# A change to a kernel

A Trainium2 kernel in raw Bass. Each change is traced through the code before it is run; then its result is given, and at the end why.

## The inputs

From the reference program:

~~~python
kernel_name = 'mk_macaron_d1_jaxref_r4_0ed17a'
~~~

The reference program's inputs, by name, type and shape:

~~~text
L0_attn_x: float32 [4, 1024, 512]
L0_attn_W_in: float32 [2048, 512]
L0_attn_conv_w: float32 [1024, 4]
L0_attn_conv_b: float32 [1024]
L0_attn_Wx: float32 [160, 1024]
L0_attn_dt_ln_w: float32 [128]
L0_attn_b_ln_w: float32 [16]
L0_attn_c_ln_w: float32 [16]
L0_attn_Wdt: float32 [1024, 128]
L0_attn_dt_bias: float32 [1024]
L0_attn_A: float32 [1024, 16]
L0_attn_D: float32 [1024]
L0_attn_Wout: float32 [512, 1024]
L0_ffn_gate_w: float32 [1408, 512]
L0_ffn_up_w: float32 [1408, 512]
L0_ffn_down_w: float32 [512, 1408]
L0_ffn_gate_s: float32 [1408]
L0_ffn_up_s: float32 [1408]
L0_ffn_down_s: float32 [512]
~~~

## The kernel

This version passes the check below. Parts that the changes do not touch are left out, as marked.

~~~python
from contextlib import ExitStack
import numpy as np
import concourse.bass as bass
from concourse import mybir
P = 128
TC = 512
NCH = 8
H = 512
NI = 8
N = 16
J = 11
R = 128
HALO = 3
SLOTS = 3
LO = "pool"
DWELL = 12.0
LAG = 3
T0 = "act"
DSUB = "pool"
TADD = "pool"
PMUL = "dve"
NT = 2
RANK = {"z": {}, "l": dict(pe=0, act=0, dve=0, pool=0), "c": dict(act=1, dve=1, pool=1),
        "m": dict(pe=1, act=1, dve=1, pool=1), "d": dict(act=2, dve=2, pool=2),
        "t": dict(pe=0, dve=3, act=3), "s": dict(act=4, dve=4, pool=4)}
GU, DN, WIN, WO = 0, 2 * J, 3 * J, 3 * J + 16
NPIECE = 3 * J + 16 + 8
EPS = 1e-5
F32 = mybir.dt.float32
F32R = mybir.dt.float32r
ALU = mybir.AluOpType
ACT = mybir.ActivationFunctionType
C_GS, C_US, C_DS, C_CW, C_CB, C_DTB, C_D, C_A = 0, 11, 22, 26, 58, 66, 74, 82
C_TLN = 210
NCONST = 211
class Counter:
    def __init__(self, handle):
        self.handle = handle
        self.n = 0
    def up(self, by):
        self.n += by
        return (self, self.n)
def span(eng, n, block):
    if eng == "pe":
        return 0.107 if block else max(n, 64) / 2400.0
    if eng == "act":
        return 0.22 + n / 1200.0
    if eng == "dve":
        return 0.12 + n / 960.0
    return 0.12 + n / 460.0
class Thread:
    def __init__(self, rank, streams, counter, name, engines):
        self.rank = rank
        self.streams = streams
        self.c = {e: counter(f"{name}_{e}") for e in engines}
    def put(self, eng, key, waits, fn, sem, time, table=None):
        waits = [w for w in waits if w is not None]
        self.streams.setdefault((eng, key), (self.rank, []))[1].append((waits, fn, sem, time, table))
    def op(self, eng, fn, *waits, n=TC, table=None):
        done = self.c[eng].up(1)
        self.put(eng, id(self), waits, fn, (self.c[eng], 1), span(eng, n, False), table)
        return done
    def matmul(self, fn, *waits, n=TC, block=False, last=False):
        done = self.c["pe"].up(1) if last else None
        self.put("pe", id(self), waits, fn, (self.c["pe"], 1) if last else None, span("pe", n, block))
        return done
    def dma(self, counter, out, in_, *waits):
        done = counter.up(16)
        size = 4
        for d in out.shape:
            size *= d
        self.put("sp", id(counter), waits, lambda e: e.dma_start(out, in_), (counter, 16), size / 370e3)
        return done
# ... lines 74 to 77 left out
    table = [None]
    switched = [0.0]
    dma = [0.0]
# ... lines 81 to 137 left out
def play(eng, items, passed):
    for waits, fn, sem, _ in items:
        for counter, value in waits:
            if passed.get(counter, 0) < value:
                passed[counter] = value
                eng.wait_ge(counter.handle, value)
        ins = fn(eng)
        if sem is not None:
            ins.then_inc(sem[0].handle, sem[1])
def macaron(nc, x_in, wp_in, wx_in, wdt_in, const_in, lnw_in, ds_in, ident_in, out):
    ctx = ExitStack()
    with ctx:
        def sb(name, shape, dt=F32):
            return ctx.enter_context(nc.sbuf_tensor(name, shape, dt))
        counters = []
        def counter(name):
            counters.append(Counter(ctx.enter_context(nc.semaphore(name))))
            return counters[-1]
        def dram(name, shape, dt=F32):
            return nc.dram_tensor(name, shape, dt).ap()
        wsp = dram("wsp", [NPIECE, P, 2, 512])
        xn_d = [dram(f"xn{s}_d", [NCH * TC, H]) for s in range(3)]
        x2_d = dram("x2_d", [NCH * TC, H])
        x3_d = dram("x3_d", [NCH * TC, H])
        u_d = dram("u_d", [NCH, NI, P, TC])
        sg_d = dram("sg_d", [NCH, NI, P, TC])
        xd_d = dram("xd_d", [NCH, NI, P, TC])
        dl_d = dram("dl_d", [NCH, NI, P, TC])
        du_d = dram("du_d", [NCH, NI, P, TC])
# ... lines 167 to 169 left out
        wxs = sb("wxs", [P, 2, NI, R + 2 * N], F32R)
        wdts = sb("wdts", [P, 2, NI * P], F32R)
        xnb = sb("xnb", [P, 4, H])
# ... lines 173 to 177 left out
        tb = sb("tb", [P, 8, TC])
        hb = sb("hb", [P, 2, TC + 4])
        ssb = sb("ssb", [P, 4, R + 2 * N])
        ssq = sb("ssq", [P, 4, 3])
        rr = sb("rr", [P, 4, 3])
        bn = sb("bn", [P, 4, 32])
        bT = sb("bT", [P, P])
        st = sb("st", [P, 4, 6])
        mv = sb("mv", [P, 4, 2])
        ve = sb("ve", [P, 4])
        rs = sb("rs", [P, 4])
        mhalf = sb("mhalf", [P, 12])
        hsave = sb("hsave", [P, NI, 4])
        cst = sb("cst", [P, NCONST])
        csh = sb("csh", [P, 11 + 11 + 4 + 40])
        lnw = sb("lnw", [P, 2 * N])
        ident = sb("ident", [P, P])
        losum = sb("losum", [P, WIN])
        lored = sb("lored", [P, 4])
        flag = sb("flag", [1, 1])
        tsn = sb("tsn", [P, TC])
        sp3 = sb("sp3", [P, 3, TC])
        dls = sb("dls", [P, 4, TC])
        dus = sb("dus", [P, 4, TC])
        bring = sb("bring", [P, 2, TC])
        sbuf = sb("sbuf", [P, 3, 4, TC])
        acc = sb("acc", [P, 4, 512])
        dsb = sb("dsb", [P, H])
        carry = sb("carry", [P, N, NI])
        cT = sb("cT", [P, 4, 4, N])
        pm = [ctx.enter_context(nc.psum_tensor(f"pm{i}", [P, 512], F32)) for i in range(6 - NT)]
        pa = [ctx.enter_context(nc.psum_tensor(f"pa{i}", [P, 512], F32)) for i in range(2)]
        pt = [ctx.enter_context(nc.psum_tensor(f"pt{i}", [P, 512], F32)) for i in range(NT)]
        streams = {}
        ENG = ("act", "dve", "pool", "pe")
        Z = Thread(RANK["z"], streams, counter, "z", ENG)
        M = Thread(RANK["m"], streams, counter, "m", ENG)
        L = Thread(RANK["l"], streams, counter, "l", ENG)
        D = Thread(RANK["d"], streams, counter, "d", ENG)
        S = Thread(RANK["s"], streams, counter, "s", ENG)
        T = Thread(RANK["t"], streams, counter, "t", ENG)
        C = Thread(RANK["c"], streams, counter, "c", ENG)
        threads = (Z, M, L, D, S, T, C)
        def ld(name, n=1):
            return [counter(f"{name}{i}") for i in range(n)]
        l_const, l_w, l_wst = ld("l_const"), ld("l_w", SLOTS), ld("l_wst", 4)
        l_xn, l_x, st_x, st_xn = ld("l_xn")[0], ld("l_x")[0], ld("st_x")[0], ld("st_xn")[0]
        st_u, st_g, st_dl, l_u = ld("st_u", 2), ld("st_g", 2), ld("st_dl")[0], ld("l_u", 2)
        st_b, l_y, l_g = ld("st_b")[0], ld("l_y", 4), ld("l_g", 3)
        l_dl, l_du, l_b, st_y = ld("l_dl", 4), ld("l_du", 4), ld("l_b", 2), ld("st_y", 2)
        st_xd, l_xd, l_ud, st_du = ld("st_xd", 3), ld("l_xd")[0], ld("l_ud")[0], ld("st_du")[0]
        stores = []
        def col(i, n=1):
            return cst[:, i:i + n]
        H_GS, H_US, H_DS, H_CW, H_CB = 0, 11, 22, 26, 58
        hc = lambda i: csh[:, i:i + 1]
        c0 = l_const[0]
        for dst, src in ((cst[:, :], const_in), (ident[:, :], ident_in),
                         (lnw[:, :], lnw_in.broadcast_to([P, 2 * N])), (dsb[:, :], ds_in.broadcast_to([P, H]))):
            t_const = Z.dma(c0, dst, src)
        t_half = Z.op("pool", lambda e: e.memset(mhalf[:, :], -0.5))
        t_bn0 = Z.op("pool", lambda e: e.memset(bn[:, :, :], 0.0))
        t_h1 = Z.op("dve", lambda e: e.tensor_scalar(csh[:, 0:11], col(C_GS, 11), 0.5, None, ALU.mult), t_const)
        Z.op("dve", lambda e: e.tensor_tensor(csh[:, 11:22], csh[:, 0:11], col(C_US, 11), ALU.mult), t_h1)
        t_dsb = Z.op("dve", lambda e: e.tensor_scalar(dsb[:, :], dsb[:, :], 0.5, None, ALU.mult))
        t_csh = Z.op("dve", lambda e: e.tensor_scalar(csh[:, 22:66], col(C_DS, 44), 0.5, None, ALU.mult))
        stage_w = tb[:, :, :].rearrange("p a n -> p (a n)")
        t_wx = Z.dma(ld("l_wx")[0], stage_w[:, 0:NI * 160], wx_in)
        t_wd = Z.dma(ld("l_wd")[0], stage_w[:, 2048:3072], wdt_in)
        t_wd2 = Z.op("dve", lambda e: e.tensor_scalar(stage_w[:, 2048:3072], stage_w[:, 2048:3072],
                                                      col(C_TLN), None, ALU.mult), t_wd)
        wxv = wxs[:, :, :, :].rearrange("p a k n -> p a (k n)")
        t_a = Z.op("act", lambda e: e.activation(wxv[:, 0, :], stage_w[:, 0:NI * 160], ACT.Copy), t_wx)
        t_b = Z.op("act", lambda e: e.activation(wdts[:, 0, :], stage_w[:, 2048:3072], ACT.Copy), t_wd2)
        t_wxsplit = Z.op("dve", lambda e: e.tensor_tensor(wxv[:, 1, :], stage_w[:, 0:NI * 160], wxv[:, 0, :],
                                              ALU.subtract), t_a)
        t_wsplit = Z.op("dve", lambda e: e.tensor_tensor(wdts[:, 1, :], stage_w[:, 2048:3072],
                                                         wdts[:, 0, :], ALU.subtract), t_b)
        raw_free, part_free, piece_ready = [None] * 4, [()] * 4, {}
        l_raw, st_p, st_q = ld("l_raw", 4), ld("st_p", 4), ld("st_q", 4)
        parts = sbuf[:, 1:3, :, :].rearrange("p a (b c) n -> p (a b) c n", c=2)
        def split_pieces(lo, hi, first):
            raw_tok = {}
            def load_raw(n):
                raw_tok[n] = Z.dma(l_raw[n % 4], sbuf[:, 0, n % 4, :], wp_in[n], raw_free[n % 4])
            for n in range(lo, min(lo + 3, hi)):
                load_raw(n)
            t_sum = None
            for n in range(lo, hi):
                r = n % 4
                if n + 3 < hi:
                    load_raw(n + 3)
                t_hi = Z.op("act", lambda e, r=r: e.activation(
                    parts[:, r, 0, :].bitcast(F32R), sbuf[:, 0, r, :], ACT.Copy), raw_tok[n], *part_free[r])
                if first:
                    t_sum = Z.op("dve", lambda e, r=r, n=n: e.scalar_tensor_tensor(
                        parts[:, r, 1, :], sbuf[:, 0, r, :], 1.0, parts[:, r, 0, :],
                        ALU.mult, ALU.not_equal, accum_out=losum[:, n:n + 1]), t_hi)
                    t_lo = t_sum
                else:
                    t_lo = Z.op("dve", lambda e, r=r: e.tensor_tensor(
                        parts[:, r, 1, :].bitcast(F32R), sbuf[:, 0, r, :], parts[:, r, 0, :].bitcast(F32R),
                        ALU.subtract), t_hi)
                raw_free[r] = t_lo
                if first:
                    t_hs = Z.dma(st_p[r], wsp[n, :, 0, :], parts[:, r, 0, :], t_hi)
                    piece_ready[n] = t_hs
                    part_free[r] = (t_hs, t_sum)
                else:
                    t_s = piece_ready[n] = Z.dma(st_q[r], wsp[n], parts[:, r, :, :], t_lo)
                    part_free[r] = (t_s,)
            return t_sum
        t_sum = split_pieces(0, WIN, True)
        t = Z.op("dve", lambda e: e.tensor_reduce(lored[:, 0:1], losum[:, :], mybir.AxisListType.X, ALU.add),
                 t_sum, n=WIN)
        t = Z.op("dve", lambda e: e.tensor_scalar(lored[:, 1:2], lored[:, 0:1], 0.0, None, ALU.is_gt), t, n=1)
        t_one = Z.op("pool", lambda e: e.memset(lored[:, 2:3], 1.0), n=1)
        t = Z.matmul(lambda e: e.matmul(pm[0][0:1, 0:1], lored[:, 1:2], lored[:, 2:3], start=True, stop=True),
                     t, t_one, n=1, last=True)
        t_flag = Z.op("dve", lambda e: e.tensor_copy(flag[:, :], pm[0][0:1, 0:1]), t, n=1)
        def build(light):
# ... lines 299 to 302 left out
            def ring_load():
                k = ring_pos[0]
                if k < len(plan):
                    ring_pos[0] += 1
                    s = k % SLOTS
                    n, form = plan[k]
                    if form == "both":
                        dst, src, w = wring[:, s, :, :], wsp[n], (piece_ready[n],)
                    elif form == "pair":
                        dst = wring[:, s, :, :]
                        src, w = wsp[n:n + 2, :, 0, :].rearrange("a p n -> p a n"), (piece_ready[n], piece_ready[n + 1])
                    else:
                        dst, src, w = wring[:, s, 0, :], wsp[n, :, 0, :], (piece_ready[n],)
                    ring_tok[k] = M.dma(l_w[s], dst.bitcast(F32), src, t_slot_free[s], *w)
            def piece(n):
                k = ring_pos[1]
                assert plan[k][0] == n, (k, plan[k], n)
                while ring_pos[0] < min(k + SLOTS, len(plan)):
                    if ring_pos[0] >= SLOTS and ring_pos[0] - SLOTS >= k:
                        break
                    ring_load()
                ring_pos[1] += 1
                return k % SLOTS, ring_tok[k]
            def release(slot, tok):
                t_slot_free[slot] = tok
            bank_n = [0]
            bank_free = [()] * (6 - NT)
            def bank():
                b = bank_n[0] % (6 - NT)
                bank_n[0] += 1
                return b, bank_free[b]
            PARTS = ((0, 0), (0, 1), (1, 0))
            HALF = ((0, 0), (0, 1))
            def mm(b, lhs, rhs, nk, n, waits, pairs=PARTS):
                total = len(pairs) * nk
                i = 0
                for pw, px in pairs:
                    for k in range(nk):
                        i += 1
                        f = lambda e, pw=pw, px=px, k=k, first=(i == 1), end=(i == total): e.matmul(
                            pm[b][:, 0:n], lhs(pw, k), rhs(px, k), start=first, stop=end)
                        t = M.matmul(f, *(waits if i == 1 else ()), n=n, last=(i == total))
                return t
            def turn(b, blocks, waits):
                for i, (dst, src) in enumerate(blocks):
                    f = lambda e, dst=dst, src=src: e.matmul(dst, src, ident[:, :], is_transpose=True,
                                                             start=True, stop=True)
                    w = tuple(waits) if i == 0 else ()
                    t = M.matmul(f, *w, block=True, last=(i == len(blocks) - 1))
                return t
            free = {"tb0": (t_wxsplit, t_wsplit), "tb4": (t_wxsplit, t_wsplit)}
            def freed(name):
                return free.get(name, ())
            def split(b_or_src, hi, lo, t_src, hi_eng="act", lo_eng="dve", waits=()):
                t_hi = M.op(hi_eng, lambda e: e.activation(hi, b_or_src, ACT.Copy), t_src, *waits)
                t_lo = M.op(lo_eng, lambda e: e.tensor_tensor(lo, b_or_src, hi, ALU.subtract), t_hi)
                return t_hi, t_lo
            def load_xn(s, c, ready):
                src = xn_d[s][c * TC:(c + 1) * TC, :].rearrange("(t p) h -> p t h", p=P)
                return M.dma(l_xn, xnb[:, :, :], src, *freed("xnb"), *ready)
            def make_xT(t_in):
                toks = []
                for k in range(4):
                    b, w = bank()
                    t = turn(b, [(pm[b][:, t * P:(t + 1) * P], xnb[:, t, k * P:(k + 1) * P])
                                 for t in range(4)], (t_in, *w))
                    t_hi, t_lo = split(pm[b][:, :], xT[:, 0, k, :], xT[:, 1, k, :], t, waits=freed("xT"))
                    bank_free[b] = (t_hi, t_lo)
                    toks += [t_hi, t_lo]
                free["xnb"] = (t,)
                return tuple(toks[-2:])
            ln_out = {}
            x_ready = {}
            def stats(tt, t_x):
                t = L.op("dve", lambda e: e.bn_stats(st[:, tt, :], tb[:, 4 + tt, :]), t_x)
                return L.op("dve", lambda e: e.bn_aggr(mv[:, tt, :], st[:, tt, :]), t, n=16)
            def normalise(s, c, t_mv):
                t = L.op("dve", lambda e: e.tensor_scalar(ve[:, :], mv[:, :, 1], EPS, None, ALU.add), t_mv, n=16)
                t = L.op("pool", lambda e: e.tensor_tensor(rs[:, :], ve[:, :], mhalf[:, 0:4], ALU.pow), t, n=900)
                for tt in range(4):
                    t_xn = L.op("dve", lambda e, tt=tt: e.tensor_scalar(
                        tb[:, tt, :], tb[:, 4 + tt, :], mv[:, tt, 0:1], rs[:, tt:tt + 1],
                        ALU.subtract, ALU.mult), t, *freed("tb0"), n=TC // 2)
                dst = xn_d[s][c * TC:(c + 1) * TC, :].rearrange("(t p) h -> p t h", p=P)
                ln_out[s, c] = L.dma(st_xn, dst, tb[:, 0:4, :], t_xn)
                free["tb0"] = (ln_out[s, c],)
                free["tb4"] = free.get("tb4", ()) + (t_xn,)
            def pre_norm(c):
                t = M.dma(l_x, tb[:, 4:8, :], x_in[c * TC:(c + 1) * TC, :].rearrange("(t p) h -> p t h", p=P),
                          *freed("tb4"))
                for tt in range(4):
                    t_mv = stats(tt, t)
                free["tb4"] = ()
                normalise(0, c, t_mv)
            def tail(nk, first_piece, scale, t_act, x_src, x_dst, s, c, last_out=False):
                t_x = M.dma(l_x, tb[:, 4:8, :], x_src[c * TC:(c + 1) * TC, :].rearrange("(t p) h -> p t h", p=P),
                            *freed("tb4"), *x_ready.get((id(x_src), c), ()))
                one = light and nk == J
                pairs = HALF if one else PARTS
                banks = [bank() for tt in range(4)]
                for k in range(nk):
                    half = k % 2 if one else 0
                    if half == 0:
                        slot, t_w = piece(first_piece + k)
                    for tt in range(4):
                        b, w = banks[tt]
                        for pw, px in pairs:
                            i, end = (pw, px) == (0, 0), (pw, px) == pairs[-1]
                            f = lambda e, b=b, pw=pw + half, px=px, k=k, tt=tt, slot=slot, start=(i and k == 0), stop=(end and k == nk - 1): e.matmul(
                                pm[b][:, :], act[:, px, k, tt * P:(tt + 1) * P], wring[:, slot, pw, :],
                                start=start, stop=stop)
                            ws = ((t_w, *t_act[k]) if i and tt == 0 else ()) + (tuple(w) if i and k == 0 else ())
                            last = end and (tt == 3 or k == nk - 1)
                            t = M.matmul(f, *ws, last=last)
                            if last and k == nk - 1:
                                banks[tt] = (b, t)
                    if half == 1 or not one or k == nk - 1:
                        release(slot, t)
                free["act"] = (t,)
                for tt in range(4):
                    b, t = banks[tt]
                    if scale is None:
                        t_o = M.op("dve", lambda e, b=b, tt=tt: e.tensor_tensor(
                            tb[:, tt, :], pm[b][:, :], dsb[:, :], ALU.mult), t, *freed("tb0"))
                        t_r = M.op(TADD, lambda e, tt=tt: e.tensor_tensor(
                            tb[:, 4 + tt, :], tb[:, tt, :], tb[:, 4 + tt, :], ALU.add), t_o, t_x)
                    else:
                        t_r = t_o = M.op("dve", lambda e, b=b, tt=tt: e.scalar_tensor_tensor(
                            tb[:, 4 + tt, :], pm[b][:, :], scale, tb[:, 4 + tt, :], ALU.mult, ALU.add), t, t_x)
                    bank_free[b] = (t_o,)
                    if not last_out:
                        t_mv = stats(tt, t_r)
                if scale is None:
                    free["tb0"] = (t_r,)
                t_s = M.dma(st_x, x_dst[c * TC:(c + 1) * TC, :].rearrange("(t p) h -> p t h", p=P),
                            tb[:, 4:8, :], t_r)
                x_ready[id(x_dst), c] = (t_s,)
                free["tb4"] = (t_s,)
                if last_out:
                    stores.append(t_s)
                else:
                    normalise(s, c, t_mv)
            def ffn(first, c):
                s_in, s_out = (0, 1) if first else (2, None)
                t_xT = make_xT(xn_tok.pop((s_in, c)))
                prefetch()
                a_tok = []
                for j in range(J):
                    r, q = j % 3, j % 2
                    slot, t_w = piece(GU + 2 * j)
                    b, w = bank()
                    t = gemm(b, slot, t_w, w, t_xT, 0 if light else None)
                    t_th = M.op("act", lambda e, b=b, q=q, j=j: e.activation(
                        th[:, q, :], pm[b][:, :], ACT.Tanh, scale=hc(H_GS + j)), t, *freed(("th", q)), table="tanh")
                    t_a = M.op("dve", lambda e, b=b, r=r, q=q: e.scalar_tensor_tensor(
                        aa[:, r, :], th[:, q, :], 1.0, pm[b][:, :], ALU.add, ALU.mult), t_th, *freed(("aa", r)))
                    free["th", q] = (t_a,)
                    bank_free[b] = (t_a,)
                    if not light:
                        slot, t_w = piece(GU + 2 * j + 1)
                    b, w = bank()
                    t = gemm(b, slot, t_w, w, t_xT, 1 if light else None)
                    t_h = M.op("dve", lambda e, b=b, r=r, j=j: e.scalar_tensor_tensor(
                        hd[:, r, :], aa[:, r, :], hc(H_US + j), pm[b][:, :], ALU.mult, ALU.mult),
                        t, t_a, *freed(("hd", r)))
                    free["aa", r] = (t_h,)
                    bank_free[b] = (t_h,)
                    t_hi, t_lo = split(hd[:, r, :], act[:, 0, j, :], act[:, 1, j, :], t_h, lo_eng=LO, waits=freed("act"))
                    free["hd", r] = (t_hi, t_lo)
                    a_tok.append((t_hi, t_lo))
                free["xT"] = (t,)
                if first:
                    tail(J, DN, None, a_tok, x_in, x2_d, 1, c)
                else:
                    tail(J, DN, None, a_tok, x3_d, out, None, c, last_out=True)
            def gemm(b, slot, t_w, w, t_xT, half=None):
                t = mm(b, lambda p, k: wring[:, slot, p if half is None else half, k * P:(k + 1) * P],
                       lambda p, k: xT[:, p, k, :], 4, TC, (t_w, *w, *t_xT), PARTS if half is None else HALF)
                if half != 0:
                    release(slot, t)
                return t
# ... lines 484 to 486 left out
            def prep_in(c):
# ... lines 488 to 491 left out
                for i in range(NI):
# ... lines 493 to 531 left out
                    t_g = M.op("dve", lambda e, b=b, r=r: e.scalar_tensor_tensor(
                        hd[:, 2, :], th[:, 1, :], 1.0, pm[b][:, :], ALU.add, ALU.mult), t_th, *freed(("hd", 2)))
                    free["th", 1] = (t_g,)
                    bank_free[b] = (t_g,)
                    t_st = M.dma(st_g[1], sg_d[c, i], hd[:, 2, :], t_g)
                    g_tok.append(t_st)
                    free["hd", 2] = (t_st,)
                free["xT"] = (t,)
                for tt in range(4):
                    b, w = bank()
                    t = mm(b, lambda p, k, tt=tt: act[:, p, k, tt * P:(tt + 1) * P],
                           lambda p, k: wxs[:, p, k, :], NI, R + 2 * N, (*w, t_hi, t_lo))
                    t_s = M.op("act", lambda e, b=b, tt=tt: e.activation(
                        ssb[:, tt, :], pm[b][:, 0:R + 2 * N], ACT.Copy), t, *freed("ssb"), n=160)
                    t_q = None
                    for a, (lo, hi_) in enumerate(((0, R), (R, R + N), (R + N, R + 2 * N))):
                        t_q = M.op("act", lambda e, b=b, tt=tt, a=a, lo=lo, hi_=hi_: e.activation(
                            pm[b][:, lo:hi_], pm[b][:, lo:hi_], ACT.Square,
                            accum_out=ssq[:, tt, a:a + 1]), t_s, *freed("ssq"), n=150)
                    bank_free[b] = (t_q,)
                free["act"] = (t,)
                t1 = L.op("dve", lambda e: e.tensor_scalar(rr[:, :, 0:1], ssq[:, :, 0:1], 1.0 / R, EPS,
                                                           ALU.mult, ALU.add), t_q, *freed("rr"), n=4)
                t2 = L.op("dve", lambda e: e.tensor_scalar(rr[:, :, 1:3], ssq[:, :, 1:3], 1.0 / N, EPS,
                                                           ALU.mult, ALU.add), t_q, n=8)
                free["ssq"] = (t2,)
                t_rr = L.op("pool", lambda e: e.tensor_tensor(
                    rr[:, :, :].rearrange("p a b -> p (a b)"), rr[:, :, :].rearrange("p a b -> p (a b)"),
                    mhalf[:, :], ALU.pow), t1, t2, n=900)
                for tt in range(4):
                    L.op("dve", lambda e, tt=tt: e.tensor_scalar(
                        tsn[:, tt * P:(tt + 1) * P], ssb[:, tt, 0:R], rr[:, tt, 0:1], None, ALU.mult),
                        t_rr, *freed("tsn"), n=R)
                    L.op("dve", lambda e, tt=tt: e.scalar_tensor_tensor(
                        bn[:, tt, 0:N], ssb[:, tt, R:R + N], rr[:, tt, 1:2], lnw[:, 0:N], ALU.mult, ALU.mult),
                        *freed("bn"), n=N)
                    t_ct = L.op("dve", lambda e, tt=tt: e.scalar_tensor_tensor(
                        cT[:, c % 4, tt, :], ssb[:, tt, R + N:R + 2 * N], rr[:, tt, 2:3], lnw[:, N:2 * N],
                        ALU.mult, ALU.mult), *cT_free.get(c % 4, ()), n=N)
                free["rr"] = free["ssb"] = (t_ct,)
                halves[c] = (t_ct, u_tok)
                post_ready[c] = (u_tok, g_tok)
            def prep_dt(c):
                t_ct, u_tok = halves.pop(c)
                b, w = bank()
                t = turn(b, [(pm[b][:, tt * P:(tt + 1) * P], tsn[:, tt * P:(tt + 1) * P]) for tt in range(4)],
                         (t_ct, *w))
                free["tsn"] = (t,)
                t_hi, t_lo = split(pm[b][:, :], act[:, 0, NI, :], act[:, 1, NI, :], t, waits=freed("act"))
                bank_free[b] = (t_hi, t_lo)
                b, w = bank()
                t = turn(b, [(pm[b][:, 0:P], bn[:, :, :].rearrange("p a b -> p (a b)"))], w)
                free["bn"] = (t,)
                t_bt = M.op("act", lambda e, b=b: e.activation(bT[:, :], pm[b][:, 0:P], ACT.Copy),
                            t, *freed("bT"), n=P)
                bank_free[b] = (t_bt,)
                for tt in range(4):
                    t_bs = M.dma(st_b, b_d[c, :, tt * P:(tt + 1) * P], bT[32 * tt:32 * tt + N, :], t_bt)
                free["bT"] = (t_bs,)
                x_tok = []
                for i in range(NI):
                    r = i % 3
                    b, w = bank()
                    t = mm(b, lambda p, k, i=i: wdts[:, p, i * P:(i + 1) * P], lambda p, k: act[:, p, NI, :],
                           1, TC, (*w, t_hi, t_lo))
                    t_x = M.op("act", lambda e, b=b, r=r, i=i: e.activation(
                        hd[:, r, :], pm[b][:, :], ACT.Identity, bias=col(C_DTB + i)), t, *freed(("hd", r)))
                    bank_free[b] = (t_x,)
                    t_st = M.dma(st_xd[r], xd_d[c, i], hd[:, r, :], t_x)
                    x_tok.append(t_st)
                    free["hd", r] = (t_st,)
                free["act"] = free["act"] + (t,)
                X_, E_, W_ = (sp3[:, a, :] for a in range(3))
                d_tok = []
                for i in range(NI):
                    t_x = D.dma(l_xd, X_, xd_d[c, i], x_tok[i], *freed("spX"))
                    t_e = D.op("act", lambda e: e.activation(E_, X_, ACT.Abs), t_x, *freed("spE"))
                    t_e = D.op("act", lambda e: e.activation(E_, E_, ACT.Exp, scale=-1.0), t_e)
                    t_w = D.op("act", lambda e: e.activation(W_, E_, ACT.Identity, bias=1.0), t_e, *freed("spW"))
                    t_q = D.op("dve", lambda e: e.scalar_tensor_tensor(
                        W_, W_, 1.0, E_, ALU.subtract, ALU.subtract), t_w)
                    t_l = D.op("act", lambda e: e.activation(E_, E_, ACT.Ln, bias=1.0), t_q, table="ln")
                    t_l = D.op(DSUB, lambda e: e.tensor_tensor(E_, E_, W_, ALU.subtract), t_l)
                    t_u = D.dma(l_ud, W_, u_d[c, i], u_tok[i], t_l)
                    t_d = D.op("dve", lambda e: e.scalar_tensor_tensor(
                        X_, X_, 0.0, E_, ALU.max, ALU.add), t_l)
                    free["spE"] = (t_d,)
                    t_du = D.op("pool", lambda e: e.tensor_tensor(W_, X_, W_, ALU.mult), t_d, t_u)
                    t_s1 = D.dma(st_dl, dl_d[c, i], X_, t_d)
                    t_s2 = D.dma(st_du, du_d[c, i], W_, t_du)
                    free["spX"] = (t_s1, t_du)
                    free["spW"] = (t_s2,)
                    d_tok.append((t_s1, t_s2))
                scan_ready[c] = (d_tok, t_bs, t_ct)
            def post(c):
                u_tok, g_tok = post_ready[c]
                y_tok = y_ready[c]
                a_tok = []
                for i in range(NI):
                    r, q, v = i % 3, i % 2, i % 4
                    w0 = freed("tb0") if i < 4 else ()
                    ysl = tb[:, v, :].rearrange("p (t n) -> p t n", t=4)
                    t_y = M.dma(l_y[v], ysl, y_d[c * TC:(c + 1) * TC, i * P:(i + 1) * P].rearrange(
                        "(t p) n -> p t n", p=P), y_tok[i // 4], *w0, *freed(("yb", v)))
                    t_u = M.dma(l_u[q], th[:, q, :], u_d[c, i], u_tok[i], *freed(("th", q)))
                    t_g = M.dma(l_g[r], aa[:, r, :], sg_d[c, i], g_tok[i], *freed(("aa", r)))
                    b, w = bank()
                    t = turn(b, [(pm[b][:, tt * P:(tt + 1) * P], ysl[:, tt, :]) for tt in range(4)], (t_y, *w))
                    free["yb", v] = (t,)
                    t_m = M.op("dve", lambda e, b=b, q=q, r=r, i=i: e.scalar_tensor_tensor(
                        hd[:, r, :], th[:, q, :], col(C_D + i), pm[b][:, :], ALU.mult, ALU.add),
                        t, t_u, *freed(("hd", r)))
                    bank_free[b] = (t_m,)
                    free["th", q] = (t_m,)
                    t_h = M.op(PMUL, lambda e, r=r: e.tensor_tensor(
                        hd[:, r, :], hd[:, r, :], aa[:, r, :], ALU.mult), t_m, t_g)
                    free["aa", r] = (t_h,)
                    t_hi, t_lo = split(hd[:, r, :], act[:, 0, i, :], act[:, 1, i, :], t_h, lo_eng=LO, waits=freed("act"))
                    free["hd", r] = (t_hi, t_lo)
                    a_tok.append((t_hi, t_lo))
                free["tb0"] = freed("tb0") + (t,)
                for v in range(4):
                    free["yb", v] = ()
                tail(NI, WO, 0.5, a_tok, x2_d, x3_d, 2, c)
# ... lines 656 to 658 left out
            def sf(name):
                return sfree.get(name, ())
# ... lines 661 to 663 left out
            def scan(c):
# ... lines 665 to 668 left out
                def load_d(ig, k):
                    dl_tok[ig, k] = S.dma(l_dl[k], dls[:, k, :], dl_d[c, 4 * ig + k], d_tok[4 * ig + k][0],
                                          *sf(("dl", k)))
                def load_u(ig, k):
                    du_tok[ig, k] = S.dma(l_du[k], dus[:, k, :], du_d[c, 4 * ig + k], d_tok[4 * ig + k][1],
                                          *sf("du"))
                def load_b(g):
                    s2 = (g0 + g) % 2
                    b_tok[g] = S.dma(l_b[s2], bring[:, s2, :], b_d[c, g % N:g % N + 1, :].broadcast_to([P, TC]),
                                     t_b, *sf(("b", s2)))
# ... lines 679 to 682 left out
                for g in range(2 * N):
# ... lines 684 to 720 left out
                    for tt in range(4):
# ... lines 722 to 738 left out
                        t_a = T.op(T0 if n == 0 else "dve", f, t_t, t_ct, *w)
                        sfree["accw", ig, tt] = (t_a,)
                        sfree["pt", pb] = (t_a,)
                    sfree["sb", s3] = (t_t, t_c)
                    if n == N - 1:
                        t_s = T.dma(st_y[ig], y_d[c * TC:(c + 1) * TC, ig * 512:(ig + 1) * 512].rearrange(
                            "(t p) n -> p t n", p=P), acc[:, :, :], t_a)
                        sfree["acc"] = (t_s,)
                        y_ready.setdefault(c, []).append(t_s)
                cT_free[c % 4] = (t_a,)
                turn_no[0] += 2 * N
            hs_tok = [None] * NI
            xn_tok = {}
            order = []
            for c in range(NCH + LAG):
                m = [("ffn1", c), ("post", c - LAG), ("prep_in", c), ("ffn2", c - LAG), ("prep_dt", c)]
                order += [(kind, k) for kind, k in m if 0 <= k < NCH]
            for kind, c in order:
                if kind[:3] == "ffn":
                    if light:
                        plan.extend((GU + 2 * j, "pair") for j in range(J))
# ... lines 760 to 769 left out
            KIND = dict(ffn1=0, prep_in=1, ffn2=2)
            want = [(KIND[k], c) for k, c in order if k in KIND]
            def prefetch():
                at[0] += 1
                if at[0] < len(want) and want[at[0]] in ln_out:
                    xn_tok[want[at[0]]] = load_xn(*want[at[0]], (ln_out[want[at[0]]],))
            def need_xn(key):
                if key not in xn_tok:
                    xn_tok[key] = load_xn(*key, (ln_out[key],))
            for c in range(NCH):
                pre_norm(c)
            if not light:
                split_pieces(0, WIN, False)
            split_pieces(WIN, NPIECE, False)
            for i in range(3):
                sfree["sb", i] = tuple(t for p in part_free for t in p)
            stage = dict(ffn1=lambda c: ffn(True, c), ffn2=lambda c: ffn(False, c), prep_in=prep_in,
                         prep_dt=prep_dt, post=post)
            for kind, c in order:
                if kind == "post":
                    scan(c)
                if kind in KIND:
                    need_xn((KIND[kind], c))
                stage[kind](c)
        split_at = {c: c.n for c in counters}
        setup_order = merge(streams, {})
        ready0, raw0, part0 = dict(piece_ready), list(raw_free), list(part_free)
        orders = {}
        for light in (True, False):
            for c in counters:
                c.n = split_at[c]
            piece_ready.clear()
            piece_ready.update(ready0)
            raw_free[:] = raw0
# ... lines 804 to 827 left out
        def _(e):
            run(e, "sp")
        @block.scalar
        def _(e):
            run(e, "act")
        @block.vector
        def _(e):
            run(e, "dve")
        @block.gpsimd
        def _(e):
            run(e, "pool")
        @block.tensor
        def _(e):
            run(e, "pe")
def _cols(v, n):
    return np.ascontiguousarray(np.asarray(v).reshape(n, P).T)
def _pieces(w, rows, kk):
    return np.asarray(w).reshape(rows, P, kk, P).transpose(0, 3, 2, 1).reshape(rows, P, kk * P)
def kernel(**inputs):
# ... lines 847 to 868 left out
    args = [nc.dram_tensor(k, v.shape, mybir.dt.from_np(v.dtype), kind="ExternalInput").ap()
            for k, v in arrays.items()]
    out = nc.dram_tensor("out", [NCH * TC, H], F32, kind="ExternalOutput").ap()
# ... lines 872 to 875 left out
~~~

## The check

Each version is built for the chip and then run in the instruction-level simulator with its race detector on. The run must end, and the outputs must be finite and agree with the reference within bounds. A version can fail by a data race, a semaphore race, a deadlock, NaN or inf, wrong values, a read of memory that it has not written, or a refusal by the build. The simulator fills memory that was never written with NaN and refuses most reads of bytes that still belong to an earlier tile.

## Change 1, to the kernel above

~~~diff
--- before.py
+++ after.py
@@ -195,8 +195,7 @@
         losum = sb("losum", [P, WIN])
         lored = sb("lored", [P, 4])
         flag = sb("flag", [1, 1])
-        tsn = sb("tsn", [P, TC])
-        sp3 = sb("sp3", [P, 3, TC])
+        sp3 = sb("sp3", [P, 5, TC])
         dls = sb("dls", [P, 4, TC])
         dus = sb("dus", [P, 4, TC])
         bring = sb("bring", [P, 2, TC])
@@ -222,10 +221,10 @@
             return [counter(f"{name}{i}") for i in range(n)]
         l_const, l_w, l_wst = ld("l_const"), ld("l_w", SLOTS), ld("l_wst", 4)
         l_xn, l_x, st_x, st_xn = ld("l_xn")[0], ld("l_x")[0], ld("st_x")[0], ld("st_xn")[0]
-        st_u, st_g, st_dl, l_u = ld("st_u", 2), ld("st_g", 2), ld("st_dl")[0], ld("l_u", 2)
+        st_u, st_g, st_dl, l_u = ld("st_u", 2), ld("st_g", 2), ld("st_dl", 2), ld("l_u", 2)
         st_b, l_y, l_g = ld("st_b")[0], ld("l_y", 4), ld("l_g", 3)
         l_dl, l_du, l_b, st_y = ld("l_dl", 4), ld("l_du", 4), ld("l_b", 2), ld("st_y", 2)
-        st_xd, l_xd, l_ud, st_du = ld("st_xd", 3), ld("l_xd")[0], ld("l_ud")[0], ld("st_du")[0]
+        st_xd, l_xd, l_ud, st_du = ld("st_xd", 3), ld("l_xd", 2), ld("l_ud", 2), ld("st_du", 2)
         stores = []
         def col(i, n=1):
             return cst[:, i:i + n]
@@ -241,18 +240,46 @@
         Z.op("dve", lambda e: e.tensor_tensor(csh[:, 11:22], csh[:, 0:11], col(C_US, 11), ALU.mult), t_h1)
         t_dsb = Z.op("dve", lambda e: e.tensor_scalar(dsb[:, :], dsb[:, :], 0.5, None, ALU.mult))
         t_csh = Z.op("dve", lambda e: e.tensor_scalar(csh[:, 22:66], col(C_DS, 44), 0.5, None, ALU.mult))
-        stage_w = tb[:, :, :].rearrange("p a n -> p (a n)")
-        t_wx = Z.dma(ld("l_wx")[0], stage_w[:, 0:NI * 160], wx_in)
-        t_wd = Z.dma(ld("l_wd")[0], stage_w[:, 2048:3072], wdt_in)
-        t_wd2 = Z.op("dve", lambda e: e.tensor_scalar(stage_w[:, 2048:3072], stage_w[:, 2048:3072],
-                                                      col(C_TLN), None, ALU.mult), t_wd)
-        wxv = wxs[:, :, :, :].rearrange("p a k n -> p a (k n)")
-        t_a = Z.op("act", lambda e: e.activation(wxv[:, 0, :], stage_w[:, 0:NI * 160], ACT.Copy), t_wx)
-        t_b = Z.op("act", lambda e: e.activation(wdts[:, 0, :], stage_w[:, 2048:3072], ACT.Copy), t_wd2)
-        t_wxsplit = Z.op("dve", lambda e: e.tensor_tensor(wxv[:, 1, :], stage_w[:, 0:NI * 160], wxv[:, 0, :],
-                                              ALU.subtract), t_a)
-        t_wsplit = Z.op("dve", lambda e: e.tensor_tensor(wdts[:, 1, :], stage_w[:, 2048:3072],
-                                                         wdts[:, 0, :], ALU.subtract), t_b)
+        def stats(tt, t_x):
+            t = L.op("dve", lambda e: e.bn_stats(st[:, tt, :], tb[:, 4 + tt, :]), t_x)
+            return L.op("dve", lambda e: e.bn_aggr(mv[:, tt, :], st[:, tt, :]), t, n=16)
+        def normalise(free, ln_out, s, c, t_mv):
+            t = L.op("dve", lambda e: e.tensor_scalar(ve[:, :], mv[:, :, 1], EPS, None, ALU.add), t_mv, n=16)
+            t = L.op("pool", lambda e: e.tensor_tensor(rs[:, :], ve[:, :], mhalf[:, 0:4], ALU.pow), t, t_half, n=900)
+            for tt in range(4):
+                t_xn = L.op("dve", lambda e, tt=tt: e.tensor_scalar(
+                    tb[:, tt, :], tb[:, 4 + tt, :], mv[:, tt, 0:1], rs[:, tt:tt + 1],
+                    ALU.subtract, ALU.mult), t, *free.get("tb0", ()), n=TC // 2)
+            dst = xn_d[s][c * TC:(c + 1) * TC, :].rearrange("(t p) h -> p t h", p=P)
+            ln_out[s, c] = L.dma(st_xn, dst, tb[:, 0:4, :], t_xn)
+            free["tb0"] = (ln_out[s, c],)
+            free["tb4"] = free.get("tb4", ()) + (t_xn,)
+        def pre_norm(free, ln_out, c):
+            t = M.dma(l_x, tb[:, 4:8, :], x_in[c * TC:(c + 1) * TC, :].rearrange("(t p) h -> p t h", p=P),
+                      *free.get("tb4", ()))
+            for tt in range(4):
+                t_mv = stats(tt, t)
+            free["tb4"] = ()
+            normalise(free, ln_out, 0, c, t_mv)
+        first_free, first_ln = {}, {}
+        pre_norm(first_free, first_ln, 0)
+        l_wx, l_wd = ld("l_wx", 2), ld("l_wd")[0]
+        def split_small():
+            wxv = wxs[:, :, :, :].rearrange("p a k n -> p a (k n)")
+            m = NI * (R + 2 * N) // 2
+            for a, buf in enumerate((dls, dus)):
+                stage = buf[:, :, :].rearrange("p a n -> p (a n)")[:, 0:m]
+                t = Z.dma(l_wx[a], stage, wx_in[:, a * m:(a + 1) * m])
+                t = Z.op("act", lambda e, a=a, stage=stage: e.activation(
+                    wxv[:, 0, a * m:(a + 1) * m], stage, ACT.Copy), t, n=m)
+                t = Z.op("dve", lambda e, a=a, stage=stage: e.tensor_tensor(
+                    wxv[:, 1, a * m:(a + 1) * m], stage, wxv[:, 0, a * m:(a + 1) * m], ALU.subtract), t, n=m)
+            stage_d = acc[:, 0:2, :].rearrange("p a n -> p (a n)")
+            t = Z.dma(l_wd, stage_d, wdt_in)
+            t = Z.op("dve", lambda e: e.tensor_scalar(stage_d, stage_d, col(C_TLN), None, ALU.mult), t, n=2 * TC)
+            t = Z.op("act", lambda e: e.activation(wdts[:, 0, :], stage_d, ACT.Copy), t, n=2 * TC)
+            return Z.op("dve", lambda e: e.tensor_tensor(wdts[:, 1, :], stage_d, wdts[:, 0, :], ALU.subtract),
+                        t, n=2 * TC)
         raw_free, part_free, piece_ready = [None] * 4, [()] * 4, {}
         l_raw, st_p, st_q = ld("l_raw", 4), ld("st_p", 4), ld("st_q", 4)
         parts = sbuf[:, 1:3, :, :].rearrange("p a (b c) n -> p (a b) c n", c=2)
@@ -280,8 +307,7 @@
                         ALU.subtract), t_hi)
                 raw_free[r] = t_lo
                 if first:
-                    t_hs = Z.dma(st_p[r], wsp[n, :, 0, :], parts[:, r, 0, :], t_hi)
-                    piece_ready[n] = t_hs
+                    t_hs = piece_ready[n] = Z.dma(st_p[r], wsp[n, :, 0, :], parts[:, r, 0, :], t_hi)
                     part_free[r] = (t_hs, t_sum)
                 else:
                     t_s = piece_ready[n] = Z.dma(st_q[r], wsp[n], parts[:, r, :, :], t_lo)
@@ -310,7 +336,8 @@
                         dst, src, w = wring[:, s, :, :], wsp[n], (piece_ready[n],)
                     elif form == "pair":
                         dst = wring[:, s, :, :]
-                        src, w = wsp[n:n + 2, :, 0, :].rearrange("a p n -> p a n"), (piece_ready[n], piece_ready[n + 1])
+                        src = wsp[n:n + 2, :, 0, :].rearrange("a p n -> p a n")
+                        w = piece_ready[n], piece_ready[n + 1]
                     else:
                         dst, src, w = wring[:, s, 0, :], wsp[n, :, 0, :], (piece_ready[n],)
                     ring_tok[k] = M.dma(l_w[s], dst.bitcast(F32), src, t_slot_free[s], *w)
@@ -350,7 +377,7 @@
                     w = tuple(waits) if i == 0 else ()
                     t = M.matmul(f, *w, block=True, last=(i == len(blocks) - 1))
                 return t
-            free = {"tb0": (t_wxsplit, t_wsplit), "tb4": (t_wxsplit, t_wsplit)}
+            free = {}
             def freed(name):
                 return free.get(name, ())
             def split(b_or_src, hi, lo, t_src, hi_eng="act", lo_eng="dve", waits=()):
@@ -360,40 +387,20 @@
             def load_xn(s, c, ready):
                 src = xn_d[s][c * TC:(c + 1) * TC, :].rearrange("(t p) h -> p t h", p=P)
                 return M.dma(l_xn, xnb[:, :, :], src, *freed("xnb"), *ready)
-            def make_xT(t_in):
+            def make_xT(t_in, src=xnb):
                 toks = []
                 for k in range(4):
                     b, w = bank()
-                    t = turn(b, [(pm[b][:, t * P:(t + 1) * P], xnb[:, t, k * P:(k + 1) * P])
+                    t = turn(b, [(pm[b][:, t * P:(t + 1) * P], src[:, t, k * P:(k + 1) * P])
                                  for t in range(4)], (t_in, *w))
                     t_hi, t_lo = split(pm[b][:, :], xT[:, 0, k, :], xT[:, 1, k, :], t, waits=freed("xT"))
                     bank_free[b] = (t_hi, t_lo)
                     toks += [t_hi, t_lo]
                 free["xnb"] = (t,)
                 return tuple(toks[-2:])
-            ln_out = {}
+            ln_out = dict(first_ln)
             x_ready = {}
-            def stats(tt, t_x):
-                t = L.op("dve", lambda e: e.bn_stats(st[:, tt, :], tb[:, 4 + tt, :]), t_x)
-                return L.op("dve", lambda e: e.bn_aggr(mv[:, tt, :], st[:, tt, :]), t, n=16)
-            def normalise(s, c, t_mv):
-                t = L.op("dve", lambda e: e.tensor_scalar(ve[:, :], mv[:, :, 1], EPS, None, ALU.add), t_mv, n=16)
-                t = L.op("pool", lambda e: e.tensor_tensor(rs[:, :], ve[:, :], mhalf[:, 0:4], ALU.pow), t, n=900)
-                for tt in range(4):
-                    t_xn = L.op("dve", lambda e, tt=tt: e.tensor_scalar(
-                        tb[:, tt, :], tb[:, 4 + tt, :], mv[:, tt, 0:1], rs[:, tt:tt + 1],
-                        ALU.subtract, ALU.mult), t, *freed("tb0"), n=TC // 2)
-                dst = xn_d[s][c * TC:(c + 1) * TC, :].rearrange("(t p) h -> p t h", p=P)
-                ln_out[s, c] = L.dma(st_xn, dst, tb[:, 0:4, :], t_xn)
-                free["tb0"] = (ln_out[s, c],)
-                free["tb4"] = free.get("tb4", ()) + (t_xn,)
-            def pre_norm(c):
-                t = M.dma(l_x, tb[:, 4:8, :], x_in[c * TC:(c + 1) * TC, :].rearrange("(t p) h -> p t h", p=P),
-                          *freed("tb4"))
-                for tt in range(4):
-                    t_mv = stats(tt, t)
-                free["tb4"] = ()
-                normalise(0, c, t_mv)
+            free.update(first_free)
             def tail(nk, first_piece, scale, t_act, x_src, x_dst, s, c, last_out=False):
                 t_x = M.dma(l_x, tb[:, 4:8, :], x_src[c * TC:(c + 1) * TC, :].rearrange("(t p) h -> p t h", p=P),
                             *freed("tb4"), *x_ready.get((id(x_src), c), ()))
@@ -441,7 +448,7 @@
                 if last_out:
                     stores.append(t_s)
                 else:
-                    normalise(s, c, t_mv)
+                    normalise(free, ln_out, s, c, t_mv)
             def ffn(first, c):
                 s_in, s_out = (0, 1) if first else (2, None)
                 t_xT = make_xT(xn_tok.pop((s_in, c)))
@@ -540,7 +547,7 @@
                 for tt in range(4):
                     b, w = bank()
                     t = mm(b, lambda p, k, tt=tt: act[:, p, k, tt * P:(tt + 1) * P],
-                           lambda p, k: wxs[:, p, k, :], NI, R + 2 * N, (*w, t_hi, t_lo))
+                           lambda p, k: wxs[:, p, k, :], NI, R + 2 * N, (*w, t_hi, t_lo, t_small[0]))
                     t_s = M.op("act", lambda e, b=b, tt=tt: e.activation(
                         ssb[:, tt, :], pm[b][:, 0:R + 2 * N], ACT.Copy), t, *freed("ssb"), n=160)
                     t_q = None
@@ -560,23 +567,22 @@
                     mhalf[:, :], ALU.pow), t1, t2, n=900)
                 for tt in range(4):
                     L.op("dve", lambda e, tt=tt: e.tensor_scalar(
-                        tsn[:, tt * P:(tt + 1) * P], ssb[:, tt, 0:R], rr[:, tt, 0:1], None, ALU.mult),
-                        t_rr, *freed("tsn"), n=R)
+                        ssb[:, tt, 0:R], ssb[:, tt, 0:R], rr[:, tt, 0:1], None, ALU.mult), t_rr, n=R)
                     L.op("dve", lambda e, tt=tt: e.scalar_tensor_tensor(
                         bn[:, tt, 0:N], ssb[:, tt, R:R + N], rr[:, tt, 1:2], lnw[:, 0:N], ALU.mult, ALU.mult),
                         *freed("bn"), n=N)
                     t_ct = L.op("dve", lambda e, tt=tt: e.scalar_tensor_tensor(
                         cT[:, c % 4, tt, :], ssb[:, tt, R + N:R + 2 * N], rr[:, tt, 2:3], lnw[:, N:2 * N],
                         ALU.mult, ALU.mult), *cT_free.get(c % 4, ()), n=N)
-                free["rr"] = free["ssb"] = (t_ct,)
+                free["rr"] = (t_ct,)
                 halves[c] = (t_ct, u_tok)
                 post_ready[c] = (u_tok, g_tok)
             def prep_dt(c):
                 t_ct, u_tok = halves.pop(c)
                 b, w = bank()
-                t = turn(b, [(pm[b][:, tt * P:(tt + 1) * P], tsn[:, tt * P:(tt + 1) * P]) for tt in range(4)],
+                t = turn(b, [(pm[b][:, tt * P:(tt + 1) * P], ssb[:, tt, 0:R]) for tt in range(4)],
                          (t_ct, *w))
-                free["tsn"] = (t,)
+                free["ssb"] = (t,)
                 t_hi, t_lo = split(pm[b][:, :], act[:, 0, NI, :], act[:, 1, NI, :], t, waits=freed("act"))
                 bank_free[b] = (t_hi, t_lo)
                 b, w = bank()
@@ -601,26 +607,27 @@
                     x_tok.append(t_st)
                     free["hd", r] = (t_st,)
                 free["act"] = free["act"] + (t,)
-                X_, E_, W_ = (sp3[:, a, :] for a in range(3))
                 d_tok = []
                 for i in range(NI):
-                    t_x = D.dma(l_xd, X_, xd_d[c, i], x_tok[i], *freed("spX"))
-                    t_e = D.op("act", lambda e: e.activation(E_, X_, ACT.Abs), t_x, *freed("spE"))
-                    t_e = D.op("act", lambda e: e.activation(E_, E_, ACT.Exp, scale=-1.0), t_e)
-                    t_w = D.op("act", lambda e: e.activation(W_, E_, ACT.Identity, bias=1.0), t_e, *freed("spW"))
-                    t_q = D.op("dve", lambda e: e.scalar_tensor_tensor(
+                    v = i % 2
+                    X_, E_, W_ = sp3[:, v, :], sp3[:, 4, :], sp3[:, 2 + v, :]
+                    t_x = D.dma(l_xd[v], X_, xd_d[c, i], x_tok[i], *freed(("spX", v)))
+                    t_e = D.op("act", lambda e, X_=X_, E_=E_, W_=W_: e.activation(E_, X_, ACT.Abs), t_x, *freed("spE"))
+                    t_e = D.op("act", lambda e, X_=X_, E_=E_, W_=W_: e.activation(E_, E_, ACT.Exp, scale=-1.0), t_e)
+                    t_w = D.op("act", lambda e, X_=X_, E_=E_, W_=W_: e.activation(W_, E_, ACT.Identity, bias=1.0), t_e, *freed(("spW", v)))
+                    t_q = D.op("dve", lambda e, X_=X_, E_=E_, W_=W_: e.scalar_tensor_tensor(
                         W_, W_, 1.0, E_, ALU.subtract, ALU.subtract), t_w)
-                    t_l = D.op("act", lambda e: e.activation(E_, E_, ACT.Ln, bias=1.0), t_q, table="ln")
-                    t_l = D.op(DSUB, lambda e: e.tensor_tensor(E_, E_, W_, ALU.subtract), t_l)
-                    t_u = D.dma(l_ud, W_, u_d[c, i], u_tok[i], t_l)
-                    t_d = D.op("dve", lambda e: e.scalar_tensor_tensor(
+                    t_l = D.op("act", lambda e, X_=X_, E_=E_, W_=W_: e.activation(E_, E_, ACT.Ln, bias=1.0), t_q, table="ln")
+                    t_l = D.op(DSUB, lambda e, X_=X_, E_=E_, W_=W_: e.tensor_tensor(E_, E_, W_, ALU.subtract), t_l)
+                    t_u = D.dma(l_ud[v], W_, u_d[c, i], u_tok[i], t_l)
+                    t_d = D.op("dve", lambda e, X_=X_, E_=E_, W_=W_: e.scalar_tensor_tensor(
                         X_, X_, 0.0, E_, ALU.max, ALU.add), t_l)
                     free["spE"] = (t_d,)
-                    t_du = D.op("pool", lambda e: e.tensor_tensor(W_, X_, W_, ALU.mult), t_d, t_u)
-                    t_s1 = D.dma(st_dl, dl_d[c, i], X_, t_d)
-                    t_s2 = D.dma(st_du, du_d[c, i], W_, t_du)
-                    free["spX"] = (t_s1, t_du)
-                    free["spW"] = (t_s2,)
+                    t_du = D.op("pool", lambda e, X_=X_, E_=E_, W_=W_: e.tensor_tensor(W_, X_, W_, ALU.mult), t_d, t_u)
+                    t_s1 = D.dma(st_dl[v], dl_d[c, i], X_, t_d)
+                    t_s2 = D.dma(st_du[v], du_d[c, i], W_, t_du)
+                    free["spX", v] = (t_s1, t_du)
+                    free["spW", v] = (t_s2,)
                     d_tok.append((t_s1, t_s2))
                 scan_ready[c] = (d_tok, t_bs, t_ct)
             def post(c):
@@ -748,6 +755,7 @@
                 cT_free[c % 4] = (t_a,)
                 turn_no[0] += 2 * N
             hs_tok = [None] * NI
+            t_small = [None]
             xn_tok = {}
             order = []
             for c in range(NCH + LAG):
@@ -776,11 +784,14 @@
             def need_xn(key):
                 if key not in xn_tok:
                     xn_tok[key] = load_xn(*key, (ln_out[key],))
-            for c in range(NCH):
-                pre_norm(c)
             if not light:
                 split_pieces(0, WIN, False)
-            split_pieces(WIN, NPIECE, False)
+            split_pieces(WIN, WO, False)
+            t_small[0] = split_small()
+            sfree["du"] = sfree["acc"] = (t_small[0],)
+            for k in range(4):
+                sfree["dl", k] = (t_small[0],)
+            split_pieces(WO, NPIECE, False)
             for i in range(3):
                 sfree["sb", i] = tuple(t for p in part_free for t in p)
             stage = dict(ffn1=lambda c: ffn(True, c), ffn2=lambda c: ffn(False, c), prep_in=prep_in,
@@ -788,6 +799,8 @@
             for kind, c in order:
                 if kind == "post":
                     scan(c)
+                if kind == "prep_in" and c + 1 < NCH:
+                    pre_norm(free, ln_out, c + 1)
                 if kind in KIND:
                     need_xn((KIND[kind], c))
                 stage[kind](c)
~~~

### Trace

1. The diff, hunk by hunk.
 - Buffers: `tsn` (2048 B per partition) goes; `sp3` grows from 3 to 5 rows (+4096 B).
 - Semaphores: `st_dl`, `l_xd`, `l_ud`, `st_du` become pairs.
 - Setup: the staging of `wx_in`/`wdt_in` in `tb` goes; `stats`, `normalise`, `pre_norm` move out of `build`; chunk 0 is normalised in setup; `split_small` stages in `dls`, `dus`, `acc`; `l_wx` becomes a pair.
 - `piece_ready` and "pair" lines: rewording only.
 - `build`: `free` starts from `first_free`, `ln_out` from `first_ln`; `make_xT` gains a default `src`.
 - `prep_in`: the `wxs` matmul waits on `t_small[0]`; `ssb` is scaled in place.
 - `prep_dt`: transposes `ssb`, frees it there; D's loop alternates `v = i % 2`.
 - End of `build`: the split is cut at WO = 49 with `split_small` between; `pre_norm(c + 1)` runs before `prep_in(c)`.

2. Space. Growth is 4096 − 2048 = 2048 B per partition. The printed tensors sum to about 118 KB before the change. `xT`, `act`, `wring`, `th`, `aa`, `hd` are declared in left-out lines. Their uses suggest 16384, 45056, 12288, 4096, 6144 and 6144 B, so about 208188 B before and 210236 B after. The Trainium skill's SBUF page gives about 208 KiB usable, 212992 B. The estimate fits with some 2.7 KB over, though it rests on inferred shapes. Semaphores grow by five (four pairs and the second `l_wx`); the printed ones stay far under 256.

3. Setup's `pre_norm(first_free, first_ln, 0)`. The load into `tb[:, 4:8]` has no wait, and nothing earlier touches `tb` now. `bn_stats` waits for it, `bn_aggr` for `bn_stats`, `ve` for the last `bn_aggr`. The pow reads `mhalf`, which is written by `t_half`, and now names `t_half`. The four `tensor_scalar` ops wait for the pow; the store waits for the last. Result: `tb0 = (ln_out[0,0],)`, `tb4 = (t_xn,)`. All names (`M`, `L`, `st`, `mv`, `xn_d`, `l_x`, `st_xn`) exist by then.

4. Two builds share that setup. Does the second see stale state? `split_at` is taken after setup, so it includes the M, L, `l_x` and `st_xn` counts, and `c.n = split_at[c]` restores them. `l_wx`, `l_wd` are created before `split_at` and stand at 0 in each build. `free = {}` then `free.update(first_free)`, and `dict(first_ln)`, are copies, so `first_free` and `first_ln` are not mutated. `merge` and the block code are partly left out; setup tokens already crossed into `build` through `piece_ready`.

5. `split_small` shapes. m = 8·160/2 = 640; `dls` and `dus` rows flatten to 2048, so 0:640 is in bounds. `wx_in[:, 0:640]` and `[:, 640:1280]` cover 1280 columns, matching `wxv[:, 0, a*m:(a+1)*m]`. `acc[:, 0:2, :]` flattens to 1024 = NI·P, matching `wdts`. The operands are SBUF on ACT and DVE, as before the move.
 Each DMA has its own semaphore: `l_wx[0]`, `l_wx[1]`, `l_wd`, all 0→16. ACT copy waits the DMA, the DVE subtract waits the copy. `C_TLN` sits in `cst`, loaded before an earlier Z DVE op that waited `t_const`.

6. Who reads `wxs` and `wdts` first? `prep_in`'s matmul `(*w, t_hi, t_lo, t_small[0])`. `t_small[0]` is the last Z DVE op of `split_small`; DVE is strict FIFO by the TensorE page, so that count also covers both `wxs` low-part subtractions, each of which waited its ACT copy. `wdts` is read in `prep_dt` on PE after a transpose that waits `t_ct`, which descends from that matmul. `t_small[0]` is set before the stage loop runs `prep_in`, so it is never None there. Closed.

7. Stage buffers against the scan. `load_d` waits `sf(("dl", k))`, `load_u` waits `sf("du")`, both now holding `t_small`. The waits in front of the `acc` writes are in scan's left-out lines. Is the `acc` write ordered anyway? `T.op(..., t_t, t_ct, *w)` waits `t_ct`, produced by L after `prep_in`'s matmul, which waited `t_small`. So `acc` staging is finished. Closed by `t_ct`.

8. The split cut. Pieces 33..48, then 49..56. Slot n % 4 continues: piece 49 uses slot 1, last used by 45, and `raw_free[1]`, `part_free[1]` hold 45's tokens. `load_raw` on `l_raw[1]` is ordered after 45's `t_lo`, which waited through `t_hi` for its load. All pieces have `piece_ready` before any stage calls `piece`.

9. `tsn` removed. `ssb[:, tt, 0:R]` is rewritten by DVE after `t_rr`; `t_rr` descends from `t_q`, whose ACT op waited `t_s`, and the last `t_q` follows all four `ssb` copies on ACT. The squares work in PSUM, not `ssb`. `bn` and `cT` read columns 128..159, outside the scaled range.
 Does the next chunk overwrite `ssb` before the transpose? `prep_in(c)` no longer frees `ssb`; `prep_dt(c)` sets `free["ssb"] = (t,)` and precedes `prep_in(c+1)` in `order`. At c = 1 the ACT copy waits chunk 0's transpose, which itself waited `t_ct`, covering the DVE readers. The transposed block is 128 by 128 fp32, as `tsn`'s was.

10. D's loop. i = 0: X = row 0, W = row 2, E = row 4. i = 1: rows 1, 3, 4. i = 2: row 0 again, load waits `("spX", 0) = (t_s1, t_du)` of i = 0. W row 2 is written by Identity after `("spW", 0)`, the `du` store. E is shared: Abs of i + 1 waits `spE = (t_d,)`, and `t_d` waits the pool subtract, the last writer; Ln's overwrite waits `t_q`, the DVE reader of E. `l_ud[v]` loads W after `t_l`, the last reader of the old W. The lambdas bind `X_`, `E_`, `W_` as defaults, so late binding cannot swap rows. i = 7 leaves v = 1 tokens that chunk c + 1's i = 1 waits on.

11. Can a semaphore of a pair be met by a different DMA? Second use of `l_xd[0]` is issued after `t_du` of i = 0, which follows that load. Second `st_dl[0]` follows the load that waited `t_s1`; second `st_du[0]` follows `t_du`, which follows the Identity that waited `t_s2`; second `l_ud[0]` follows the same. With one flight per semaphore the DMA page's shared-semaphore hazard does not arise.

12. Moved `pre_norm(c + 1)`. At c = 0, after `ffn1(0)`, `tb4 = (t_s, t_xn)` and `tb0 = (ln_out[1,0],)`; the x load waits both of the former, the normalise writes wait the latter. At c = 4, `post(1)` precedes: its tail waits the last transpose through `freed("tb0")`, then leaves `ln_out[2,1]`. `ffn2`'s tail afterwards waits `tb4 = (t_xn,)` and `tb0 = (ln_out[0,c+1],)`. The last call is c = 6, for chunk 7. `l_x` and `st_xn` stay at one flight each, since each issue descends from the earlier completion.

13. Is `ln_out[0, c+1]` present when needed? `ffn1(0)` uses `first_ln`; `ffn1(c+1)` comes after `prep_in(c)`. `prefetch` in `ffn1(0)` tests `(1,0)`, absent, so `need_xn` loads it later; in `prep_in(0)` it finds `(0,1)`. No KeyError. Could queues cycle? L's pre_norm ops wait only on an x load and earlier stores, never on later M work.

14. Weighing. No printed line shows an unordered access, a lost wait or a bad shape. The riskiest new access is `ssb` held until `prep_dt`, closed by `free["ssb"] = (t,)` after the transpose; next is the late write of `wxs`, closed by `t_small[0]`. What remains is the tight space estimate and the left-out `merge`. The forecast is a pass.

Verdict before the run: it passes the check (chance of passing: 86 in 100).

### Result

The version passed the check.

## Why change 1 passed

A near version failed with a data race:

~~~text
RaceCondition: Single-core race (core 0)
READ(mhalf) without proper synchronization with prior op WRITE(mhalf) which is Pool instruction #5, but this READ is only synchronized with Pool instructions through #4.
Prior Instruction I-37061 :  PL Memset out=[dt.float32@mhalf_set:[[12, 128], [1, 12]]] mode=Const constant=3204448256  update:S[z_pool]++1
Current Instruction I-37065 :  PL TensorTensor wait:S[l_dve]>=9 out=[dt.float32@rs_set:[[4, 128], [1, 4]]] in=[dt.float32@ve_set:[[4, 128], [1, 4]], dt.float32@mhalf_set:[[12, 128], [1, 4]]] op=AluOpType.pow  update:S[l_pool]++1
~~~

From that version to this one:

~~~diff
--- before.py
+++ after.py
@@ -18,5 +18,5 @@
 T0 = "act"
 DSUB = "pool"
-TADD = "dve"
+TADD = "pool"
 PMUL = "dve"
 NT = 2
@@ -246,5 +246,5 @@
         def normalise(free, ln_out, s, c, t_mv):
             t = L.op("dve", lambda e: e.tensor_scalar(ve[:, :], mv[:, :, 1], EPS, None, ALU.add), t_mv, n=16)
-            t = L.op("pool", lambda e: e.tensor_tensor(rs[:, :], ve[:, :], mhalf[:, 0:4], ALU.pow), t, n=900)
+            t = L.op("pool", lambda e: e.tensor_tensor(rs[:, :], ve[:, :], mhalf[:, 0:4], ALU.pow), t, t_half, n=900)
             for tt in range(4):
                 t_xn = L.op("dve", lambda e, tt=tt: e.tensor_scalar(
~~~

The easiest place to break was the first `normalise`, now in setup. Its Pool `pow` reads `mhalf[:, 0:4]`, which another thread's Pool memset (`t_half`) writes. In the near version that `pow` waited only for `t`. The message shows exactly that: `wait:S[l_dve]>=9` (four `bn_stats`, four `bn_aggr`, one `ve` op), and the read of `mhalf` not synchronized with the memset I-37061. Those DVE ops descend from the load of `x_in`, not from the memset.

This version adds `t_half` to the wait, so the memset's increment of `z_pool` precedes the read. The later `rr` pow on Pool also reads `mhalf`, after that wait.

The kernel before the change lacked `t_half` there too. What likely protected it was its late `pre_norm`: DVE had already run `t_flag`, whose matmul waited for `t_one`, a later `z_pool` memset. Moving chunk 0 ahead of that removed the cover.

The rule that one Pool instruction does not order the next without a wait comes from the message. The Trainium skill's GPSIMD page warns of staleness where a different core wrote; here both operands start at partition 0, so each core reads its own partitions. Harm on a chip was not run.

The trace in hindsight. The forecast was right. Step 3 decided it: the pow "now names `t_half`". It did not say that the move had removed an older cover, and step 14 ranked `ssb` and `wxs` as riskier.

Step 13 is false in "wait only on an x load and earlier stores": the pow also waits for `t_half`, a Pool memset, and the L ops wait for one another. Its conclusion stands.

Recounted and correct: 118076 B printed, 208188 B before and 210236 B after on the guessed shapes, five more semaphores, m = 640, slot 1 for piece 49.

Step 2 rested on inferred shapes; steps 4, 7 and 13 touch left-out lines. The pass settles that the build accepts the space and that the merged order ran without deadlock.

To carry over. When a block moves to an earlier point in a multi-stream kernel, list each constant it reads and find the wait that orders its writer there, even when writer and reader share the Pool queue; an indirect chain at the old place may not exist at the new one.
